# A change to a kernel

A Trainium2 kernel in raw Bass. Each change is traced through the code before it is run; then its result is given, and at the end why.

## The inputs

From the reference program:

~~~python
kernel_name = 'mk_adaln_d2_jaxref_r8_11a483'
~~~

The reference program's inputs, by name, type and shape:

~~~text
L0_attn_inputs: float32 [8, 1024, 128]
L0_attn_Wq: float32 [128, 32]
L0_attn_Wk: float32 [128, 32]
L0_attn_Wvdown: float32 [128, 32]
L0_attn_Wvup: float32 [32, 128]
L0_ffn_Wg: float32 [128, 128]
L0_ffn_bg: float32 [128]
L0_ffn_We: float32 [8, 128, 128]
L0_ffn_be: float32 [8, 128]
L0_c: float32 [8, 128]
L0_wmod: float32 [128, 768]
L1_attn_Wq: float32 [128, 128]
L1_attn_Wk: float32 [128, 128]
L1_attn_Wv: float32 [128, 128]
L1_attn_Wout: float32 [128, 128]
L1_attn_bout: float32 [128]
L1_ffn_W1: float32 [8, 512, 128]
L1_ffn_b1: float32 [8, 512]
L1_ffn_W2: float32 [8, 128, 512]
L1_ffn_b2: float32 [8, 128]
L1_c: float32 [8, 128]
L1_wmod: float32 [128, 768]
~~~

## The kernel

This version passes the check below. Parts that the changes do not touch are left out, as marked.

~~~python
import numpy as np
import concourse.bass as bass
import concourse.mybir as mybir
F32 = mybir.dt.float32
BF16 = mybir.dt.bfloat16
U32 = mybir.dt.uint32
ALU = mybir.AluOpType
ACT = mybir.ActivationFunctionType
AX = mybir.AxisListType
P = 128
B, N, C = 8, 1024, 128
T = N // P
D0 = 32
EXPERTS = 8
HEADS, DH = 16, 8
INTER = 512
KC = INTER // P
BANK = 512
HALVES = N // BANK
EPS = 1e-5
NEG = float(np.finfo(np.float32).min)
PARTS = 3
# ... lines 23 to 28 stand in the diff
GROUP = 2
GROUPS = HEADS // 2 // GROUP
SLOTS = 3
VW = DH + 1
# ... lines 33 to 37 left out
def chunks(i):
    return [(c, min(BANK, (i + 1) * P - c)) for c in range(0, (i + 1) * P, BANK)]
def blocks(i):
# ... lines 41 to 49 stand in the diff
        if 1 <= n < T + 1:
            out += [(1, ("softmax", n - 1))]
# ... lines 52 to 58 left out
def half_line(half):
    first = 4 * half
    out = [(0, ("stats", 1, half, 0)), (1, ("stats", 1, half, 1)), (1, ("apply", 1, half)), (3, ("channels", 1, half)),
           (2, ("wg", half)), (1, ("top", half, 0)), (1, ("top", half, 1)), (1, ("index", half, 0)), (1, ("index", half, 1)),
           (0, ("gating", half, 0)), (1, ("onehot", half)), (0, ("gating", half, 1)), (1, ("onehotT", half)), (1, ("over_gating", half)),
           (0, ("masks_out", half)), (3, ("masks_load", half)), (6, ("hm", first)), (1, ("hm", first + 1)), (1, ("moe_a", first))]
    for t in range(first, first + 4):
        out += [(1, ("moe_a", t))] if t > first else []
# ... lines 67 to 73 stand in the diff
             (2, ("wout_mm", 0)), (1, ("wout_mm", 1)), (1, ("stats_b", 0, 0)), (1, ("stats_b", 0, 1)), (1, ("stats_b", 1, 0)),
             (0, ("apply_b", 0)), (1, ("stats_b", 1, 1)), (1, ("apply_b", 1)), (1, ("x_wff",)), (1, ("channels_b", 0)), (1, ("ffn", 0)),
             (1, ("channels_b", 1)), (1, ("ffn", 1))]
NM_LINE = [(0, ("maxima",)), (1, ("nm_split",)), (5, ("nm",))]
# ... lines 78 to 83 stand in the diff
FRONT_FROM, WEIGHTS_FROM, BACK_FROM, LOAD_BEFORE = -2 * LEAD - 64, 90, 4, 11
WORK = {"gates": 5, "channels": 6, "g0": 9, "v0": 11, "scores": 8, "transpose_p": 6, "wg": 11, "onehotT": 4, "moe_a": 11,
        "moe": 10, "qk1": 11, "v1": 11, "nm": 1, "w2T": 6, "wff_a": 10, "wff": 12, "wout_mm": 11, "channels_b": 6, "ffn": 11}
# ... lines 87 to 98 left out
        self.at, self.start, self.behind = 0, start, behind
# ... lines 100 to 111 left out
        if held is None and all(line.done() for line in until):
# ... lines 113 to 151 left out
        self.bank, self.filled, self.by, self.emptied, self.before = bank, filled, by, emptied, before
def side_table(first, plan, last):
    table, held, counts, filled = {}, {}, {"act": 0, "dve": 0}, 0
    steps = [s for at in sorted(plan) for s in plan[at]]
    for stages, banks in ((first, 2 * BUFFERS + 1), (steps, 1), (last, 2 * BUFFERS + 1)):
        n = 0
        for stage in stages:
            by = EMPTIED_BY.get(stage[0])
            if by:
                counts[by] += 1
                filled += 1
                bank = n % banks
# ... lines 164 to 176 left out
class Engine:
    def __init__(self, e, own):
        self.e, self.own, self.count, self.waited = e, own, 0, {}
    def wait_ge(self, sem, value):
        if value > self.waited.get(sem.name, 0):
            self.waited[sem.name] = value
            self.e.wait_ge(sem, value)
    def tally(self, instruction):
        instruction.then_inc(self.own, 1)
        self.count += 1
# ... lines 187 to 196 stand in the diff
w12_in wout x_bias sums_in numer_in recip over_sums_out over_sums_in numer stats_b small_b xn_b x_wff out0 out1""".split()
def build(nc, ctx, x_in, Wq0, Wk0, Wvdown, Wvup, Wg, bg, We, be, c0, wmod0,
          Wq1, Wk1, Wv1, Wout, bout, W1, b1, W2, b2, c1, wmod1, consts, select, out):
    S = {name: ctx.enter_context(nc.semaphore(name)) for name in SEMAPHORES}
    first, plan, last = make_plan()
    side, before_steps = side_table(first, plan, last)
# ... lines 203 to 206 left out
    side_psum = ctx.enter_context(nc.psum_tensor("side_psum", [P, BANK], F32))
    buffers = [ctx.enter_context(nc.psum_tensor(f"buffer{i}", [P, 2, BANK], F32)) for i in range(BUFFERS)]
    psum = [side_psum[:, :], *(t[:, h, :] for t in buffers for h in range(2))]
    const_sb = sb("consts", [P, 2 * P + EXPERTS])
    ident, tril, iota8 = const_sb[:, 0:P], const_sb[:, P:2 * P], const_sb[:, 2 * P:]
    ident_bf = sb("ident_bf", [P, P], BF16)
    minus_half = sb("minus_half", [P, T])
    wqk0, a0 = sb("wqk0", [C, 2, D0]), sb("a0", [C, C])
    wv0 = sb("wv0", [C, C])
    wg, we = sb("wg", [C, C]), sb("we", [C, EXPERTS, C])
    bg_rows, bout_rows = sb("bg_rows", [P, C]), sb("bout_rows", [P, C])
    be3 = sb("be3", [PARTS * EXPERTS, C], BF16)
    wT1 = sb("wT1", [P, 4, P])
    b1_nat, b1T, b2_sb = sb("b1_nat", [B * KC, P]), sb("b1T", [P, B * KC]), sb("b2_sb", [B, C])
    cT = sb("cT", [C, 2, B])
    modT = sb("modT", [C, 2, 4, B])
    gate_sb = sb("gate_sb", [B, 4, C])
    gates = [sb(f"gates{i}", [P, 4, C]) for i in range(3)]
# ... lines 225 to 229 left out
    wv0b = sb("wv0b", [C, C])
    qk1_parts = [sb("q1_parts", [P, PARTS, N], BF16), sb("k1_parts", [P, PARTS, N], BF16)]
    hT0, g0 = sb("hT0", [C, N]), sb("g0", [C, N])
    rest, q1_rest = sb("rest", [P, N]), sb("q1_rest", [P, N])
    v0 = sb("v0", [P, T, C + 1])
# ... lines 235 to 237 left out
    nm0, rs0 = sb("nm0", [P, T]), sb("rs0", [P, T])
# ... lines 239 to 243 left out
    onehotT = sb("onehotT", [PARTS * EXPERTS, N], BF16)
    masks = sb("masks", [C, EXPERTS, N], BF16)
    hm = [sb(f"hm{i}", [C, EXPERTS, P]) for i in range(2)]
    q_ops = sb("q_ops", [P, SLOTS, GROUP, N], BF16)
    k_ops = sb("k_ops", [P, SLOTS, GROUP, N], BF16)
    v1 = [sb(f"v1_{i}", [P, T, HEADS, VW]) for i in range(2)]
    p_sb = [sb(f"p{i}", [P, 2, BANK]) for i in range(4)]
    mx = [sb(f"row_max{i}", [P, 2, T, HALVES]) for i in range(2)]
    nm, nm_r = sb("nm", [P, 2, T]), sb("nm_r", [P, 2, T])
# ... lines 253 to 263 left out
    wmod = [t[:, 0:6 * C].rearrange("p (j c) -> p j c", c=C) for t in (numer, over_sums)]
    w_nat = w1_sb
    gate_s = w2_sb[0:B, :].rearrange("p (j c) -> p j c", c=C)
    c_sb, c_e = (hT_b[0:B, i * 2 * C:(i + 1) * 2 * C].rearrange("p (l c) -> p l c", c=C) for i in range(2))
    wvd, wvu, wvdT = hT_b[:, 512:512 + D0], hT_b[0:D0, 640:640 + C], hT_b[0:D0, 768:768 + C]
    wqkT = xn_b[0:D0, 0:2, :]
    be_f, be_r = o_sb[0:EXPERTS, 0:C], o_sb[0:EXPERTS, C:2 * C]
# ... lines 271 to 277 stand in the diff
    def batch_row(b):
        return ident[0:B, b:b + 1].broadcast_to([B, P])
    def rows(tile):
        return tile.unsqueeze(1).broadcast_to([P, T, C])
    def two(half, part):
        return range(4 * half + 2 * part, 4 * half + 2 * part + 2)
    def halves(half):
        return slice(4 * half, 4 * half + 4), slice(half * BANK, (half + 1) * BANK)
# ... lines 286 to 292 stand in the diff
        return (S[f"{name}{half}"], 2 * b + which) if which else (S[f"{name}_attn{half}"], b + 1)
    def unit(kind, n):
        at = unit_at[kind, n]
        before = unit_order[at - BUFFERS] if at >= BUFFERS else None
# ... lines 297 to 302 stand in the diff
        e, pe = nc.tensor, Engine(nc.tensor, S["pe_own"])
        def empty(key):
            u = side[key]
            if u.before:
                pe.wait_ge(S["side_" + u.before.by], u.before.emptied)
            return psum[u.bank]
        def emptied(*key):
            u = side[key]
            pe.wait_ge(S["side_" + u.by], u.emptied)
        def four(v, weight, moving):
# ... lines 313 to 356 stand in the diff
                m = e.transpose(v[:, j * P:(j + 1) * P], xn[:, 4 * half + j, :], ident)
            m.then_inc(S["side_filled"], 1)
        def channels(b, which, half):
            v = empty(("channels", b, which, half))
            pe.wait_ge(*norm("xn", b, which, half))
            transposes(v, xn_f if which else xn_attn, half)
        def g0_stage(b, half):
            v = empty(("g0", b, half))
            emptied("channels", b, 0, half)
# ... lines 366 to 371 stand in the diff
        def scores(b, i, c):
            v = empty(("scores", b, i, c))
            at, w = chunks(i)[c]
            emptied("channels", b, 0, c)
            emptied("g0", b, i // 4)
            e.matmul(v[:, 0:w], g0[:, i * P:(i + 1) * P], hT0[:, at:at + w], start=True, stop=True).then_inc(S["side_filled"], 1)
        def transpose_p(b, i, c):
            v = empty(("transpose_p", b, i, c))
            pe.wait_ge(S["p0"], b * T + i + 1)
# ... lines 381 to 383 left out
        def times_v_a(b, i):
# ... lines 385 to 388 left out
            pe.wait_ge(S["later"], b + 1)
# ... lines 390 to 404 left out
        def onehotT_stage(b, half):
# ... lines 406 to 419 left out
        def moe(b, t):
# ... lines 421 to 424 left out
        def qk1(b, w, half):
# ... lines 426 to 428 left out
        def v1_stage(b, half):
# ... lines 430 to 475 left out
        def max_scores(n):
            pair, i, half = n // (2 * T), n // 2 % T, n % 2
            slot, of = pair // GROUP % SLOTS, pair % GROUP
# ... lines 479 to 484 left out
        def exp_scores(n):
            pair, kb, half = n // (2 * T), n // 2 % T, n % 2
            slot, of = pair // GROUP % SLOTS, pair % GROUP
# ... lines 488 to 493 left out
        def values(step):
# ... lines 495 to 502 left out
            for hh in range(2):
                for half in range(HALVES):
                    q = 32 * (2 * hh + half)
                    m = e.matmul(pv_psum[q:q + VW, :], v1[b % 2][:, kb, 2 * hp + hh, :], p_sb[(2 * step + half) % 4][:, hh, :],
# ... lines 507 to 512 stand in the diff
            if bank:
                pe.wait_ge(S["side_" + u.by], u.emptied)
# ... lines 515 to 527 left out
    def scalar_program():
        e, act = nc.scalar, Engine(nc.scalar, S["act_own"])
        def filled(*key):
            act.wait_ge(S["side_filled"], side[key].filled)
            return psum[side[key].bank]
        def four(v):
            return v.rearrange("p (t c) -> p t c", c=C)
# ... lines 535 to 554 stand in the diff
                act.wait_ge(S["side_dve"], side["wff", b - 3].emptied)
                for half in range(HALVES):
                    act.wait_ge(S[f"x2_{half}"], b - 2)
# ... lines 558 to 564 stand in the diff
                act.wait_ge(S["side_filled"], side["v1", b - 1, half].filled)
            if which == 2:
                act.wait_ge(S["hm"], b * T + 4 * half + 4)
            block, j = divmod(which, 2)
            hT = hT_f if which else hT0
            e.activation(hT[:, halves(half)[1]], v, ACT.Identity, scale=modT[:, block, 2 * j + 1, b:b + 1],
                         bias=modT[:, block, 2 * j, b:b + 1]).then_inc(S["side_act"], 1)
        def g0_stage(b, half):
# ... lines 573 to 575 left out
            e.copy(g0[:, halves(half)[1]], v).then_inc(S["side_act"], 1)
        def v0_stage(b, half):
# ... lines 578 to 580 left out
            e.copy(v0[:, halves(half)[0], 0:C], four(v)).then_inc(S["side_act"], 1)
        def scores(b, i, c):
# ... lines 583 to 587 left out
            e.copy(s0[i % 2][:, P + at:P + at + w], v[:, 0:w]).then_inc(S["side_act"], 1)
        def exp0(b, i):
            s, n = s0[i % 2], (i + 1) * P
            start = P if i == T - 1 else 0
            act.wait_ge(S["nm0"], b * T + i + 1)
            e.activation(s[:, start:P + n], s[:, start:P + n], ACT.Exp, bias=nm0[:, i:i + 1]).then_inc(S["p0"], 1)
        def transpose_p(b, i, c):
# ... lines 595 to 598 left out
            e.copy(p0T[i % 2][:, some[0]:some[-1] + 1, :].rearrange("p k q -> p (k q)"), v[:, 0:len(some) * P]).then_inc(S["side_act"], 1)
        def gating(b, half, part):
            act.wait_ge(S[f"index{half}"], 2 * b + part + 1)
# ... lines 602 to 606 left out
        def onehotT_stage(b, half):
            v, cols = filled("onehotT", b, half), halves(half)[1]
            if b:
                act.wait_ge(S["side_filled"], side["moe", b - 1, 4 * half + 3].filled)
                act.wait_ge(S[f"masks_out{half}"], 16 * b)
            e.copy(onehotT[:, cols], v.bitcast(BF16)[0:PARTS * EXPERTS, 0:BANK]).then_inc(S["side_act"], 1)
        def moe(b, t):
            v = filled("moe", b, t)
            act.wait_ge(S[f"gp{t // 4}"], b + 1)
            act.wait_ge(S[f"gexp{t // 4}"], b + 1)
# ... lines 617 to 629 stand in the diff
            e.copy(v1[b % 2][:, halves(half)[0], :, 0:DH], v.rearrange("p (t h d) -> p t h d", t=4, d=DH)).then_inc(S["side_act"], 1)
        def nm_stage(pair):
# ... lines 632 to 634 left out
            e.copy(nm_rows[pair % 2][:, :], v).then_inc(S["side_act"], 1)
        def w2T_stage(b):
# ... lines 637 to 639 left out
            e.copy(w2T[:, :, :].rearrange("p k c -> p (k c)"), v).then_inc(S["side_act"], 1)
        def channels_b(b, half):
            v = filled("channels_b", b, half)
            act.wait_ge(S["wv0"], 1)
            if b:
# ... lines 645 to 651 stand in the diff
            act.wait_ge(S["pv_done"], step - 1)
            act.wait_ge(S["exp_filled"], n + 1)
            e.activation(p_sb[n % 4][:, :, :], unit("exp", n)[0][:, :, :], ACT.Exp).then_inc(S["exp_done"], 1)
        def copy_values(pair):
            act.wait_ge(S["pv_done"], T * (pair + 1))
            act.wait_ge(S["attention_out"], 64 * pair)
# ... lines 658 to 665 stand in the diff
            if h > 1 and h % UNITS == 1:
                copy_values(h // UNITS - 1)
# ... lines 668 to 673 left out
    def vector_program():
        e, dve = nc.vector, Engine(nc.vector, S["dve_own"])
        def after(instruction):
            dve.wait_ge(dve.own, dve.tally(instruction))
# ... lines 678 to 683 left out
        e.memset(v0[:, :, C:C + 1], 1.0).then_inc(S["v0_ones"], 1)
# ... lines 685 to 698 left out
        def stats(b, which, half, part):
            if which == 0:
                dve.wait_ge(*loaded(b))
            if which == 1:
                dve.wait_ge(S["side_dve"], side["times_v", b, 4 * half + 2 * part + 1].emptied)
# ... lines 704 to 714 left out
        for half, part in ((0, 0), (0, 1), (1, 0), (1, 1)):
            stats(0, 0, half, part)
        dve.wait_ge(S["c_exp"], 1)
        after(e.tensor_scalar(c_e[:, :, :], c_e[:, :, :], 1.0, None, ALU.add))
        after(e.reciprocal(c_e[:, :, :], c_e[:, :, :]))
# ... lines 720 to 758 stand in the diff
        def times_v(b, i):
            o, x = filled("times_v", b, i), xs[b % 4]
            after(e.reciprocal(rs0[:, i:i + 1], o[:, C:C + 1]))
            e.scalar_tensor_tensor(x[:, i, :], o[:, 0:C], rs0[:, i:i + 1], x[:, i, :], ALU.mult, ALU.add).then_inc(S["side_dve"], 1)
        def wg_stage(b, half):
            v = filled("wg", b, half)
            dve.wait_ge(S["side_filled"], side["channels", b, 1, half].filled)
            e.tensor_tensor(xn_f[:, halves(half)[0], :], four(v), bg_rows[:, :].unsqueeze(1).broadcast_to([P, 4, C]), op=ALU.add).then_inc(S["side_dve"], 1)
        def top(b, half, part):
            dve.wait_ge(S["side_dve"], side["wg", b, half].emptied)
# ... lines 769 to 771 left out
        def index(b, half, part):
            dve.wait_ge(S[f"top{half}"], 2 * b + part + 1)
# ... lines 774 to 776 left out
        def onehot_stage(b, half):
# ... lines 778 to 781 left out
            if b:
                dve.wait_ge(S["side_filled"], side["onehotT", b - 1, half].filled)
# ... lines 784 to 804 left out
        def numerators(b, half):
# ... lines 806 to 809 left out
            cols = halves(half)[1]
# ... lines 811 to 823 left out
        def ffn(b, half):
            v, x, tiles = filled("ffn", b, half), xs[b % 4], halves(half)[0]
            dve.wait_ge(S["x_wff"], b + 1)
            e.tensor_tensor(x[:, tiles, :], four(v), x[:, tiles, :], op=ALU.add).then_inc(S["side_dve"], 1)
# ... lines 828 to 847 left out
    def gpsimd_program():
# ... lines 849 to 858 stand in the diff
            after(e.tensor_scalar(sm[:, 1, tiles], mv[:, tiles, 1], 1.0, EPS, ALU.mult, ALU.add))
            e.tensor_tensor(sm[:, 2, tiles], sm[:, 1, tiles], minus_half[:, tiles], op=ALU.pow).then_inc(signal, 1)
        def norm_apply(src, xn, sm, half, small, signal):
# ... lines 862 to 866 left out
        def stats(b, which, half, part):
# ... lines 868 to 870 left out
            pool.wait_ge(*norm("stats", b, which, half))
            pool.wait_ge(*(norm("xn", b, 1, half) if which == 2 else norm("xn", b - 1, 2 * which, half)))
            mv, sm = (mv_f, sm_f) if which else (mv_attn, sm_attn)
            norm_small(mv, sm, half, norm("small", b, which, half)[0])
        def apply(b, which, half):
            if b == 0:
                return
# ... lines 878 to 884 stand in the diff
            norm_apply(xs[b % 4], xn, sm, half, norm("small", b, which, half), norm("xn", b, which, half)[0])
        stats(0, 0, 0, 1)
        stats(0, 0, 1, 1)
        def gates_stage(b):
            pool.wait_ge(S["side_act"], side["gates", b].emptied)
            pool.wait_ge(S["wv0"], 1)
# ... lines 891 to 904 stand in the diff
            if b:
                pool.wait_ge(S["side_filled"], side["times_v", b - 1, T - 1].filled)
            after(e.tensor_scalar(v0_later[:, T - 2, :], v0[:, T - 1, :], 1.0, 0.0, ALU.mult, ALU.add))
# ... lines 908 to 911 left out
            m.then_inc(S["later"], 1)
        def scores(b, i, c):
            s, n = s0[i % 2], (i + 1) * P
            if c == 0 and i < T - 1:
                before = (b, i - 2) if i >= 2 else (b - 1, i + T - 2)
                if before[0] >= 0:
                    pool.wait_ge(S["side_filled"], side["transpose_p", *before, len(blocks(before[1])) - 1].filled)
# ... lines 919 to 925 stand in the diff
            if not part:
                return
            tiles = halves(half)[0]
            pool.wait_ge(S[f"top{half}"], 2 * b + 2)
            e.tensor_scalar(ngmx[:, tiles], top8[:, tiles, 0], -1.0, 0.0, ALU.mult, ALU.add).then_inc(S[f"ngmx{half}"], 1)
        def hm_stage(b, t):
            pool.wait_ge(S["side_act"], side["channels", b, 1, t // 4].emptied)
            pool.wait_ge(S[f"masks_in{t // 4}"], 16 * (b + 1))
            if (b, t) >= (0, 2):
                before = (b, t - 2) if t >= 2 else (b - 1, t + T - 2)
                if before[0] >= 0:
                    pool.wait_ge(S["side_filled"], side["moe", *before].filled)
            cols = slice(t * P, (t + 1) * P)
            e.tensor_tensor(hm[t % 2][:, :, :], masks[:, :, cols], hT_f[:, cols].unsqueeze(1).broadcast_to([C, EXPERTS, P]),
                            op=ALU.mult).then_inc(S["hm"], 1)
        def residual(b, q):
            tiles, x = halves(q)[0], xs[b % 4]
            pool.wait_ge(S["side_act"], side["moe", b, 4 * q + 3].emptied)
            after(e.tensor_tensor(xn_f[:, tiles, :], xn_f[:, tiles, :], gates[b % 3][:, 1, :].unsqueeze(1).broadcast_to([P, 4, C]), op=ALU.mult))
            e.tensor_tensor(x[:, tiles, :], x[:, tiles, :], xn_f[:, tiles, :], op=ALU.add).then_inc(S[f"x2_{q}"], 1)
# ... lines 946 to 953 left out
        def wout_stage(b):
            gate = gates[b % 3]
# ... lines 956 to 967 left out
        def numerators(b, half):
# ... lines 969 to 972 left out
            cols = halves(half)[1]
# ... lines 974 to 986 left out
        def x_wff(b):
            x = xs[b % 4]
            pool.wait_ge(S["side_dve"], side["wff", b].emptied)
            pool.wait_ge(S["xn_b"], 2 * b + 2)
            e.tensor_tensor(x[:, :, :], x[:, :, :], rows(wff[:, 1, :]), op=ALU.add).then_inc(S["x_wff"], 1)
# ... lines 992 to 1004 left out
    def sync_program():
        e, sp = nc.sync, Engine(nc.sync, None)
        def load_x(b):
            if b >= 4:
                sp.wait_ge(S[f"out{b % 2}"], 32 * ((b - 4) // 2 + 1))
            e.dma_start(xs[b % 4][:, :, :], x_in[b].rearrange("(t p) c -> p t c", p=P)).then_inc(S[f"in_x{b % 4}"], 16)
        load_x(0)
        for dst, src in ((c_sb[:, 0, :], c0), (c_sb[:, 1, :], c1), (const_sb[:, :], consts)):
# ... lines 1013 to 1022 stand in the diff
                         (b1_nat[:, :], b1.rearrange("g (k o) -> (g k) o", o=P)), (b2_sb[:, :], b2)):
            e.dma_start(dst, src).then_inc(S["in_rest"], 16)
        load_x(1)
# ... lines 1026 to 1038 stand in the diff
            sp.wait_ge(S[f"masks_in{half}"], 16 * b)
            e.dma_start(masks_dram[:, cols], onehotT[0:EXPERTS, cols]).then_inc(S[f"masks_out{half}"], 16)
        def masks_load(b, half):
            cols = halves(half)[1]
            sp.wait_ge(S[f"masks_out{half}"], 16 * (b + 1))
            if b:
# ... lines 1045 to 1059 stand in the diff
            for hh in range(2):
                at = ROW_HALF * hh + K_MAX
                dst = q_ops[at:at + PARTS, slot, of, :].rearrange("r (i q) -> r i q", q=P)
                e.dma_start(dst, nm_rows[buf][PARTS * T * hh:PARTS * T * (hh + 1), :]).then_inc(S[f"maxima{buf}"], 16)
        def values_out(pair):
            b, hp = divmod(pair, HEADS // 2)
            sp.wait_ge(S["pv_copied"], pair + 1)
            if b >= 2:
                sp.wait_ge(S["numer_in"], 16 * (b - 1))
                sp.wait_ge(S["sums_in"], 16 * (b - 1))
            for hh in range(2):
                for half in range(HALVES):
                    q = 32 * (2 * hh + half)
                    e.dma_start(attention_dram[b % 2, 2 * hp + hh, :, halves(half)[1]], o_sb[q:q + VW, :]).then_inc(S["attention_out"], 16)
        def load_w12(b):
            if b:
                sp.wait_ge(S["side_filled"], side["wff", b - 1].filled)
            sp.wait_ge(S["wT1"], 1)
            sp.wait_ge(S["gate"], 1)
            e.dma_start(w1_sb[:, :, :], W1[b].rearrange("(k o) c -> o k c", o=P)).then_inc(S["w12_in"], 16)
            e.dma_start(w2_sb[:, :], W2[b]).then_inc(S["w12_in"], 16)
        def sums_load(b):
            sp.wait_ge(S["attention_out"], 64 * (b + 1) * HEADS // 2)
# ... lines 1083 to 1096 left out
        def ffn(b, half):
            tiles = halves(half)[0]
            sp.wait_ge(S["side_dve"], side["ffn", b, half].emptied)
# ... lines 1100 to 1119 left out
        for name, *at in last:
            if name in stages:
# ... lines 1122 to 1128 stand in the diff
    gpsimd_program()
    sync_program()
# ... lines 1131 to 1148 left out
~~~

## The check

Each version is built for the chip and then run in the instruction-level simulator with its race detector on. The run must end, and the outputs must be finite and agree with the reference within bounds. A version can fail by a data race, a semaphore race, a deadlock, NaN or inf, wrong values, a read of memory that it has not written, or a refusal by the build. The simulator fills memory that was never written with NaN and refuses most reads of bytes that still belong to an earlier tile.

## Change 1, to the kernel above

~~~diff
--- before.py
+++ after.py
@@ -23,6 +23,8 @@
 Q_PART = (0, 0, 0, 1, 1, 2)
 K_PART = (0, 1, 2, 0, 1, 0)
 PRODUCTS = len(Q_PART)
+PART_RUNS = (((0, 3, 0), (3, 5, 1), (5, 6, 2)), ((0, 3, 0), (3, 5, 0), (5, 6, 0)))
+STORES = 2 * len(PART_RUNS[0])
 K_MAX = PRODUCTS * 8
 K_EXP = K_MAX + PARTS
 ROW_HALF = 64
@@ -41,9 +43,9 @@
     some = list(range(1 if i == T - 1 else 0, i + 2))
     return [some[c:c + 4] for c in range(0, len(some), 4)]
 def front_line():
-    out = [(0, ("gates",)), (0, ("stats", 0, 0, 0)), (1, ("stats", 0, 0, 1)), (1, ("stats", 0, 1, 0)), (1, ("stats", 0, 1, 1)),
+    out = [(0, ("stats", 0, 0, 0)), (1, ("stats", 0, 0, 1)), (1, ("stats", 0, 1, 0)), (1, ("stats", 0, 1, 1)),
            (0, ("apply", 0, 0)), (2, ("apply", 0, 1)), (1, ("channels", 0, 0)), (1, ("g0", 0)), (1, ("channels", 0, 1)),
-           (1, ("g0", 1)), (1, ("v0", 0)), (1, ("v0", 1)), (0, ("later",))]
+           (1, ("g0", 1)), (1, ("gates",)), (1, ("v0", 0)), (1, ("v0", 1)), (0, ("later",))]
     for n in range(T + 3):
         if 2 <= n < T + 2:
             out += [(1, ("transpose_p", n - 2, c)) for c in range(len(blocks(n - 2)))]
@@ -67,7 +69,7 @@
         out += [(1, ("moe", t))] + ([(0, ("hm", t + 2))] if t < first + 2 else [])
     out += [(1, ("residual", half)), (2, ("stats", 2, half, 0)), (1, ("stats", 2, half, 1)), (1, ("apply", 2, half)), (3, ("channels", 2, half))]
     for w in range(2):
-        out += [(2 - w, ("qk1", w, half))] + ([(0, ("parts", w))] if half else [])
+        out += [(2 - w, ("qk1", w, half)), (0, ("parts", w, half))]
     return out + [(1, ("v1", half))]
 WEIGHTS_LINE = [(0, ("load_w12",)), (5, ("wout",)), (0, ("w2T",)), (2, ("wff_a",)), (1, ("wff",)), (1, ("x_bias",))]
 BACK_LINE = [(0, ("sums_load",)), (5, ("sums",)), (2, ("sums_out",)), (3, ("sums_in",)), (5, ("numerators", 0)), (1, ("numerators", 1)),
@@ -78,6 +80,7 @@
 EMPTIED_BY = {"gates": "act", "channels": "act", "g0": "act", "v0": "act", "scores": "act", "transpose_p": "act",
               "times_v": "dve", "wg": "dve", "onehotT": "act", "moe": "act", "qk1": "act", "v1": "act",
               "w2T": "act", "wff": "dve", "wout_mm": "dve", "channels_b": "act", "ffn": "dve", "nm": "act"}
+ZERO_TEST_ON_DVE = 2
 ON_DVE = {"stats", "softmax", "times_v", "wg", "top", "index", "onehot", "over_gating", "wff", "wout_mm", "stats_b", "ffn", "maxima"}
 ON_ACT = {"exp0", "gating"} | {name for name, by in EMPTIED_BY.items() if by == "act"} - {"nm"}
 SPLIT_FROM = 4
@@ -187,10 +190,10 @@
         return self.count
 SEMAPHORES = """pe_own act_own dve_own pool_own
 in_c in_first in_rest in_x0 in_x1 in_x2 in_x3 be3_in
-c_exp c_silu c_transposed cT mod_mm mod gate_mm gate wvd_transposed wvdT wv0_mm wv0 wqk_transposed wqkT a0_mm a0 w_transposed wT1 b1_transposed b1T
+c_exp c_silu c_transposed cT mod_mm0 mod_mm1 mod gate_mm gate wvd_transposed wvdT wv0_mm wv0 wqk_transposed wqkT a0_mm a0 w_transposed wT1 b1_transposed b1T
 half_ready v0_ones v1_ones pv_zero be_split operands_set ident_bf
 side_filled side_act side_dve
-wv0b stats0 stats1 small0 small1 xn0 xn1 stats_attn0 stats_attn1 small_attn0 small_attn1 xn_attn0 xn_attn1 split later masked nm0 p0 top0 top1 ngmx0 ngmx1 index0 index1 onehot0 onehot1
+wv0b stats0 stats1 small0 small1 xn0 xn1 stats_attn0 stats_attn1 small_attn0 small_attn1 xn_attn0 xn_attn1 split0_0 split0_1 split1_0 split1_1 later masked nm0 p0 top0 top1 ngmx0 ngmx1 index0 index1 onehot0 onehot1
 masks_out0 masks_out1 masks_in0 masks_in1 hm gexp0 gexp1 gp0 gp1 x2_0 x2_1 parts0 parts1
 max_filled max_done exp_filled exp_done pv_done pv_copied attention_out operands0 operands1 operands2
 nm nm_split maxima0 maxima1
@@ -271,7 +274,7 @@
     be_parts = o_sb[0:EXPERTS, 2 * C:2 * C + PARTS * C // 2].bitcast(BF16).rearrange("p (r c) -> p r c", c=C)
     wff = sb("wff", [C, 2, C])
     woutb, boutb = sb("woutb", [C, C]), sb("boutb", [P, C])
-    products_dram = nc.dram_tensor("products", [2, 2, HEADS, PRODUCTS, DH, N], BF16, kind="Internal").ap()
+    products_dram = nc.dram_tensor("products", [2, 2, PRODUCTS, HEADS * DH, N], BF16, kind="Internal").ap()
     masks_dram = nc.dram_tensor("masks_rows", [EXPERTS, N], BF16, kind="Internal").ap()
     attention_dram = nc.dram_tensor("attention", [2, HEADS, VW, N], F32, kind="Internal").ap()
     over_sums_dram = nc.dram_tensor("over_sums_rows", [HEADS, N], F32, kind="Internal").ap()
@@ -286,7 +289,7 @@
     def loaded(b):
         return S[f"in_x{b % 4}"], 16 * (b // 4 + 1)
     def operands(g):
-        return S[f"operands{g % SLOTS}"], 4 * 16 * (g // SLOTS + 1)
+        return S[f"operands{g % SLOTS}"], 4 * GROUP * 16 * (g // SLOTS + 1)
     def maxima_in(pair):
         return S[f"maxima{pair % 2}"], 2 * 16 * (pair // 2 + 1)
     def norm(name, b, which, half):
@@ -297,6 +300,19 @@
         return buffers[at % BUFFERS], before
     def qk1_rest(w):
         return xn_f[:, :, :].rearrange("p t c -> p (t c)") if w else q1_rest
+    def store_parts(queue, b, w, half):
+        cols = halves(half)[1]
+        for r0, r1, part in PART_RUNS[w]:
+            src = qk1_parts[w][:, part:part + r1 - r0, cols] if w else qk1_parts[w][:, part:part + 1, cols].broadcast_to([P, r1 - r0, BANK])
+            dst = products_dram[b % 2, w, r0:r1, :, cols].rearrange("r p n -> p r n")
+            queue.dma_start(dst, src).then_inc(S[f"parts{w}"], 16)
+    def fetch_operands(queue, g, w):
+        b, slot, p0 = g // GROUPS, g % SLOTS, (g % GROUPS) * GROUP
+        for of in range(GROUP):
+            for hh in range(2):
+                head = DH * (2 * (p0 + of) + hh)
+                queue.dma_start((q_ops, k_ops)[w][rows_of(hh, K_MAX), slot, of, :],
+                                products_dram[b % 2, w, :, head:head + DH, :]).then_inc(S[f"operands{slot}"], 16)
     def rows_of(hh, count):
         return slice(ROW_HALF * hh, ROW_HALF * hh + count)
     def tensor_program():
@@ -313,44 +329,45 @@
             for j in range(4):
                 m = e.matmul(v[:, j * C:(j + 1) * C], weight(j), moving, start=True, stop=True)
             m.then_inc(S["side_filled"], 1)
+        mod_view = psum[5][:, 0:2 * 4 * B].rearrange("p (l j b) -> p l j b", l=2, j=4)
+        def modulations(l):
+            for j, six in enumerate((0, 1, 3, 4)):
+                m = e.matmul(mod_view[:, l, j, :], wmod[l][:, six, :], cT[:, l, :], start=True, stop=True)
+            m.then_inc(S[f"mod_mm{l}"], 1)
         pe.wait_ge(S["c_silu"], 1)
         pe.wait_ge(S["in_c"], 48)
         for j in range(2):
-            m = e.transpose(psum[0][:, j * B:(j + 1) * B], c_e[:, j, :], ident[0:B, 0:B])
+            m = e.transpose(psum[6][:, j * B:(j + 1) * B], c_e[:, j, :], ident[0:B, 0:B])
         m.then_inc(S["c_transposed"], 1)
         pe.wait_ge(S["cT"], 1)
-        pe.wait_ge(S["in_first"], 64)
-        mod_view = psum[1][:, 0:2 * 4 * B].rearrange("p (l j b) -> p l j b", l=2, j=4)
-        for l in range(2):
-            for j, six in enumerate((0, 1, 3, 4)):
-                m = e.matmul(mod_view[:, l, j, :], wmod[l][:, six, :], cT[:, l, :], start=True, stop=True)
-        m.then_inc(S["mod_mm"], 1)
-        gate_view = psum[2][0:B, :].rearrange("p (j c) -> p j c", c=C)
-        for l in range(2):
-            for j, six in enumerate((2, 5)):
-                m = e.matmul(gate_view[:, 2 * l + j, :], cT[:, l, :], wmod[l][:, six, :], start=True, stop=True)
-        m.then_inc(S["gate_mm"], 1)
-        e.transpose(psum[3][0:D0, 0:C], wvd[:, :], ident).then_inc(S["wvd_transposed"], 1)
-        pe.wait_ge(S["wvdT"], 1)
-        e.matmul(psum[4][:, 0:C], wvdT[:, :], wvu[:, :], start=True, stop=True).then_inc(S["wv0_mm"], 1)
-        pe.wait_ge(S["in_rest"], 13 * 16)
-        for j in range(2):
-            m = e.transpose(psum[3][0:D0, j * C:(j + 1) * C], wqk0[:, j, :], ident)
-        m.then_inc(S["wqk_transposed"], 1)
-        for j in range(4):
-            m = e.transpose(psum[5][:, j * P:(j + 1) * P], w_nat[:, j, :], ident)
-        m.then_inc(S["w_transposed"], 1)
-        e.transpose(psum[6][:, 0:B * KC], b1_nat[:, :], ident[0:B * KC, 0:B * KC]).then_inc(S["b1_transposed"], 1)
-        pe.wait_ge(S["wqkT"], 1)
-        pe.wait_ge(S["wv0"], 1)
-        e.matmul(psum[4][:, 0:C], wqkT[:, 0, :], wqkT[:, 1, :], start=True, stop=True).then_inc(S["a0_mm"], 1)
-        pe.wait_ge(S["mod"], 1)
-        pe.wait_ge(S["gate"], 1)
-        pe.wait_ge(S["wT1"], 1)
-        pe.wait_ge(S["b1T"], 1)
-        pe.wait_ge(S["a0"], 1)
+        pe.wait_ge(S["in_first"], 96)
+        modulations(0)
+        def weights():
+            for j in range(2):
+                m = e.transpose(psum[6][0:D0, j * C:(j + 1) * C], wqk0[:, j, :], ident)
+            m.then_inc(S["wqk_transposed"], 1)
+            e.transpose(psum[6][0:D0, 2 * C:3 * C], wvd[:, :], ident).then_inc(S["wvd_transposed"], 1)
+            gate_view = psum[4][0:B, :].rearrange("p (j c) -> p j c", c=C)
+            for l in range(2):
+                for j, six in enumerate((2, 5)):
+                    m = e.matmul(gate_view[:, 2 * l + j, :], cT[:, l, :], wmod[l][:, six, :], start=True, stop=True)
+            m.then_inc(S["gate_mm"], 1)
+            pe.wait_ge(S["wqkT"], 1)
+            e.matmul(psum[2][:, 0:C], wqkT[:, 0, :], wqkT[:, 1, :], start=True, stop=True).then_inc(S["a0_mm"], 1)
+            pe.wait_ge(S["wvdT"], 1)
+            e.matmul(psum[3][:, 0:C], wvdT[:, :], wvu[:, :], start=True, stop=True).then_inc(S["wv0_mm"], 1)
+            modulations(1)
+            pe.wait_ge(S["in_rest"], 11 * 16)
+            e.transpose(psum[3][:, C:C + B * KC], b1_nat[:, :], ident[0:B * KC, 0:B * KC]).then_inc(S["b1_transposed"], 1)
+            for j in range(4):
+                m = e.transpose(psum[6][:, j * P:(j + 1) * P], w_nat[:, j, :], ident)
+            m.then_inc(S["w_transposed"], 1)
+            pe.wait_ge(S["a0"], 1)
+            pe.wait_ge(S["wv0"], 1)
+            pe.wait_ge(S["b1T"], 1)
         def gates_stage(b):
             v = empty(("gates", b))
+            pe.wait_ge(S["gate"], 1)
             e.matmul(v, batch_row(b), gate_sb[:, :, :].rearrange("p j c -> p (j c)"), start=True, stop=True).then_inc(S["side_filled"], 1)
         def transposes(v, xn, half):
             for j in range(4):
@@ -366,6 +383,8 @@
             e.matmul(v, a0[:, :], hT0[:, halves(half)[1]], start=True, stop=True).then_inc(S["side_filled"], 1)
         def v0_stage(b, half):
             v = empty(("v0", b, half))
+            pe.wait_ge(S["mod"], 2)
+            pe.wait_ge(S["wT1"], 1)
             emptied("channels", b, 0, half)
             pe.wait_ge(S["wv0b"], b + 1)
             four(v, lambda j: hT0[:, (4 * half + j) * P:(4 * half + j + 1) * P], wv0b[:, :])
@@ -507,6 +526,8 @@
                                  start=kb == 0, stop=kb == T - 1)
             m.then_inc(S["pv_done"], 1)
         for name, *at in first:
+            if (name, *at) == ("g0", 0, 0):
+                weights()
             if name in stages:
                 stages[name](*at)
         for bank, u in before_steps.items():
@@ -535,20 +556,21 @@
         act.wait_ge(S["in_c"], 48)
         e.activation(c_e[:, :, :], c_sb[:, :, :], ACT.Exp, scale=-1.0).then_inc(S["c_exp"], 1)
         act.wait_ge(S["c_transposed"], 1)
-        e.copy(cT[:, :, :], psum[0][:, 0:2 * B].rearrange("p (l b) -> p l b", b=B)).then_inc(S["cT"], 1)
-        act.wait_ge(S["wvd_transposed"], 1)
-        e.copy(wvdT[:, :], psum[3][0:D0, 0:C]).then_inc(S["wvdT"], 1)
-        act.wait_ge(S["wv0_mm"], 1)
-        e.copy(wv0[:, :], psum[4][:, 0:C]).then_inc(S["wv0"], 1)
-        act.wait_ge(S["wqk_transposed"], 1)
-        e.copy(wqkT[:, :, :], psum[3][0:D0, 0:2 * C].rearrange("p (j c) -> p j c", c=C)).then_inc(S["wqkT"], 1)
-        act.wait_ge(S["w_transposed"], 1)
-        e.mul(wT1[:, 0:2, :], psum[5][:, 0:2 * P].rearrange("p (j h) -> p j h", h=P), DH ** -0.25)
-        e.copy(wT1[:, 2:4, :], psum[5][:, 2 * P:].rearrange("p (j h) -> p j h", h=P)).then_inc(S["wT1"], 1)
-        act.wait_ge(S["b1_transposed"], 1)
-        e.copy(b1T[:, :], psum[6][:, 0:B * KC]).then_inc(S["b1T"], 1)
-        act.wait_ge(S["a0_mm"], 1)
-        e.mul(a0[:, :], psum[4][:, 0:C], D0 ** -0.5).then_inc(S["a0"], 1)
+        e.copy(cT[:, :, :], psum[6][:, 0:2 * B].rearrange("p (l b) -> p l b", b=B)).then_inc(S["cT"], 1)
+        def weights():
+            act.wait_ge(S["wqk_transposed"], 1)
+            e.copy(wqkT[:, :, :], psum[6][0:D0, 0:2 * C].rearrange("p (j c) -> p j c", c=C)).then_inc(S["wqkT"], 1)
+            act.wait_ge(S["wvd_transposed"], 1)
+            e.copy(wvdT[:, :], psum[6][0:D0, 2 * C:3 * C]).then_inc(S["wvdT"], 1)
+            act.wait_ge(S["a0_mm"], 1)
+            e.mul(a0[:, :], psum[2][:, 0:C], D0 ** -0.5).then_inc(S["a0"], 1)
+            act.wait_ge(S["wv0_mm"], 1)
+            e.copy(wv0[:, :], psum[3][:, 0:C]).then_inc(S["wv0"], 1)
+            act.wait_ge(S["b1_transposed"], 1)
+            e.copy(b1T[:, :], psum[3][:, C:C + B * KC]).then_inc(S["b1T"], 1)
+            act.wait_ge(S["w_transposed"], 1)
+            e.mul(wT1[:, 0:2, :], psum[6][:, 0:2 * P].rearrange("p (j h) -> p j h", h=P), DH ** -0.25)
+            e.copy(wT1[:, 2:4, :], psum[6][:, 2 * P:].rearrange("p (j h) -> p j h", h=P)).then_inc(S["wT1"], 1)
         def gates_stage(b):
             v = filled("gates", b)
             if b >= 3:
@@ -558,7 +580,7 @@
             e.copy(gates[b % 3][:, :, :].rearrange("p j c -> p (j c)"), v).then_inc(S["side_act"], 1)
         def channels(b, which, half):
             v = filled("channels", b, which, half)
-            act.wait_ge(S["mod"], 1)
+            act.wait_ge(S["mod"], 1 + which // 2)
             if which == 0 and b:
                 act.wait_ge(S["side_filled"], side["scores", b - 1, T - 1, 1].filled)
             if which == 1 and b:
@@ -617,13 +639,17 @@
             e.activation(xn_f[:, t, :], v[:, 0:C], ACT.Relu, scale=gp[:, t:t + 1]).then_inc(S["side_act"], 1)
         def qk1(b, w, half):
             v, cols = filled("qk1", b, w, half), halves(half)[1]
-            act.wait_ge(S[f"parts{w}"], 16 * PRODUCTS * b)
+            act.wait_ge(S[f"parts{w}"], 16 * STORES * b)
             e.copy(qk1_parts[w][:, 0, cols], v)
             if w:
                 act.wait_ge(S["side_filled"], side["channels", b, 2, half].filled)
             else:
-                act.wait_ge(S["split"], 2 * b - 1)
+                act.wait_ge(S[f"split0_{half}"], b)
             e.copy(qk1_rest(w)[:, cols], v).then_inc(S["side_act"], 1)
+        def parts(b, w, half):
+            if (b, w) == (0, 1):
+                act.wait_ge(S[f"split1_{half}"], 1)
+                store_parts(e, b, w, half)
         def v1_stage(b, half):
             v = filled("v1", b, half)
             act.wait_ge(S["pv_done"], (b - 1) * PERIOD)
@@ -645,7 +671,7 @@
                 act.wait_ge(S["side_filled"], side["ffn", b - 1, 1].filled)
             e.activation(hT_b[:, halves(half)[1]], v, ACT.Identity, scale=modT[:, 1, 3, b:b + 1], bias=modT[:, 1, 2, b:b + 1]).then_inc(S["side_act"], 1)
         stages = {"gates": gates_stage, "channels": channels, "g0": g0_stage, "v0": v0_stage, "scores": scores, "exp0": exp0,
-                  "transpose_p": transpose_p, "gating": gating, "onehotT": onehotT_stage, "moe": moe, "qk1": qk1, "v1": v1_stage,
+                  "transpose_p": transpose_p, "gating": gating, "onehotT": onehotT_stage, "moe": moe, "qk1": qk1, "parts": parts, "v1": v1_stage,
                   "nm": nm_stage, "w2T": w2T_stage, "channels_b": channels_b}
         def exps(n):
             step = n // 2
@@ -658,8 +684,13 @@
             act.wait_ge(S["be3_in"], PARTS * 16)
             e.copy(o_sb[:, :], pv_psum[:, :]).then_inc(S["pv_copied"], 1)
         for name, *at in first:
+            if (name, *at) == ("g0", 0, 0):
+                weights()
             if name in stages:
                 stages[name](*at)
+        act.wait_ge(S["operands_set"], 2)
+        act.wait_ge(S["parts1"], 16 * STORES)
+        fetch_operands(e, 0, 1)
         for h in range(-2 * LEAD, PAIRS * UNITS + 2):
             if 0 <= h < PAIRS * UNITS:
                 exps(h)
@@ -720,39 +751,45 @@
         e.tensor_tensor(c_e[:, :, :], c_e[:, :, :], c_sb[:, :, :], op=ALU.mult).then_inc(S["c_silu"], 1)
         apply(0, 0, 0)
         apply(0, 0, 1)
+        mod_view = psum[5][:, 0:2 * 4 * B].rearrange("p (l j b) -> p l j b", l=2, j=4)
+        def modulations(l):
+            dve.wait_ge(S[f"mod_mm{l}"], 1)
+            e.tensor_copy(modT[:, l, 0::2, :], mod_view[:, l, 0::2, :])
+            e.tensor_scalar(modT[:, l, 1::2, :], mod_view[:, l, 1::2, :], 1.0, None, ALU.add).then_inc(S["mod"], 1)
+        modulations(0)
         e.tensor_copy(ident_bf[:, :], ident).then_inc(S["ident_bf"], 1)
-        dve.wait_ge(S["mod_mm"], 1)
-        mod_view = psum[1][:, 0:2 * 4 * B].rearrange("p (l j b) -> p l j b", l=2, j=4)
-        e.tensor_copy(modT[:, :, 0::2, :], mod_view[:, :, 0::2, :])
-        e.tensor_scalar(modT[:, :, 1::2, :], mod_view[:, :, 1::2, :], 1.0, None, ALU.add).then_inc(S["mod"], 1)
         dve.wait_ge(S["gate_mm"], 1)
-        gate_view = psum[2][0:B, :].rearrange("p (j c) -> p j c", c=C)
+        gate_view = psum[4][0:B, :].rearrange("p (j c) -> p j c", c=C)
         flat, sign2 = gate_sb[:, :, :].rearrange("p j c -> p (j c)"), gate_s.rearrange("p j c -> p (j c)")
         e.tensor_scalar(gate_s, gate_view, 0.0, 2.0, ALU.is_ge, ALU.mult)
         after(e.tensor_copy(gate_sb[:, :, :], gate_view))
         after(e.scalar_tensor_tensor(flat, sign2, -1.0, flat, ALU.add, ALU.mult))
         after(e.tensor_scalar(flat, flat, 0.25, None, ALU.max))
         e.scalar_tensor_tensor(flat, sign2, -1.0, flat, ALU.add, ALU.mult).then_inc(S["gate"], 1)
+        modulations(1)
         e.memset(pv_psum[:, :], 0.0).then_inc(S["pv_zero"], 1)
         for v in v1:
             e.memset(v[:, :, :, DH:VW], 1.0).then_inc(S["v1_ones"], 1)
-        dve.wait_ge(S["in_rest"], 13 * 16)
+        dve.wait_ge(S["in_rest"], 11 * 16)
         after(e.tensor_copy(be_parts[:, 0, :], be_f[:, :]))
         after(e.tensor_tensor(be_r[:, :], be_f[:, :], be_parts[:, 0, :], op=ALU.subtract))
         after(e.tensor_copy(be_parts[:, 1, :], be_r[:, :]))
         e.tensor_tensor(be_parts[:, 2, :], be_r[:, :], be_parts[:, 1, :], op=ALU.subtract).then_inc(S["be_split"], 1)
-        def split(parts, r, rows_):
-            after(e.tensor_tensor(r[0:rows_, :], r[0:rows_, :], parts[0:rows_, 0, :], op=ALU.subtract))
-            after(e.tensor_scalar(parts[0:rows_, 1, :], r[0:rows_, :], 1.0, 0.0, ALU.mult, ALU.add))
-            e.tensor_tensor(parts[0:rows_, 2, :], r[0:rows_, :], parts[0:rows_, 1, :], op=ALU.subtract).then_inc(S["split"], 1)
-        def parts(b, w):
+        for hh in range(2):
+            e.memset(k_ops[ROW_HALF * hh + 32:ROW_HALF * (hh + 1), :, :, :], 1.0).then_inc(S["operands_set"], 1)
+        def parts(b, w, half):
             if b:
                 return
-            dve.wait_ge(S["side_act"], side["qk1", b, w, 1].emptied)
-            split(qk1_parts[w], qk1_rest(w), P)
+            dve.wait_ge(S["side_act"], side["qk1", b, w, half].emptied)
+            p, r = qk1_parts[w][:, :, halves(half)[1]], qk1_rest(w)[:, halves(half)[1]]
+            after(e.tensor_tensor(r, r, p[:, 0, :], op=ALU.subtract))
+            after(e.tensor_copy(p[:, 1, :], r))
+            e.tensor_tensor(p[:, 2, :], r, p[:, 1, :], op=ALU.subtract).then_inc(S[f"split{w}_{half}"], 1)
         def softmax(b, i):
             s, n = s0[i % 2], (i + 1) * P
             dve.wait_ge(S["masked"], b * T + i + 1)
+            if b < ZERO_TEST_ON_DVE:
+                after(e.tensor_scalar(rest[:, 0:n], s[:, P:P + n], 0.0, NEG, ALU.is_equal, ALU.mult))
             after(e.tensor_tensor_reduce(out=s[:, P:P + n], in0=s[:, P:P + n], in1=rest[:, 0:n], scale=1.0, scalar=NEG,
                                          op0=ALU.add, op1=ALU.max, accum_out=mx0[:, i:i + 1]))
             e.tensor_scalar(nm0[:, i:i + 1], mx0[:, i:i + 1], -1.0, None, ALU.mult).then_inc(S["nm0"], 1)
@@ -849,10 +886,6 @@
         e, pool = nc.gpsimd, Engine(nc.gpsimd, S["pool_own"])
         def after(instruction):
             pool.wait_ge(pool.own, pool.tally(instruction))
-        for hh in range(2):
-            after(e.memset(k_ops[ROW_HALF * hh + 32:ROW_HALF * (hh + 1), :, :, :], 1.0))
-        e.memset(nm_r[:, :, :], 0.0).then_inc(S["operands_set"], 1)
-        pool.wait_ge(S["operands_set"], 1)
         def norm_small(mv, sm, half, signal):
             tiles = halves(half)[0]
             e.tensor_scalar(sm[:, 0, tiles], mv[:, tiles, 0], -1.0, 0.0, ALU.mult, ALU.add)
@@ -878,7 +911,7 @@
             if which == 0:
                 pool.wait_ge(S["side_filled"], side["channels", b - 1, 0, half].filled)
             if which == 1:
-                pool.wait_ge(S["split"], 2 * b)
+                pool.wait_ge(S[f"split1_{half}"], b)
             if which == 2:
                 pool.wait_ge(S[f"x2_{half}"], b + 1)
             xn, sm = (xn_f, sm_f) if which else (xn_attn, sm_attn)
@@ -891,14 +924,14 @@
             if b:
                 pool.wait_ge(S["side_filled"], side["v0", b - 1, 1].filled)
             e.tensor_tensor(wv0b[:, :], wv0[:, :], gates[b % 3][:, 0, :], op=ALU.mult).then_inc(S["wv0b"], 1)
-        def split(parts, r, rows_):
-            after(e.tensor_tensor(r[0:rows_, :], r[0:rows_, :], parts[0:rows_, 0, :], op=ALU.subtract))
-            after(e.tensor_scalar(parts[0:rows_, 1, :], r[0:rows_, :], 1.0, 0.0, ALU.mult, ALU.add))
-            e.tensor_tensor(parts[0:rows_, 2, :], r[0:rows_, :], parts[0:rows_, 1, :], op=ALU.subtract).then_inc(S["split"], 1)
-        def parts(b, w):
-            if b:
-                pool.wait_ge(S["side_act"], side["qk1", b, w, 1].emptied)
-                split(qk1_parts[w], qk1_rest(w), P)
+        def parts(b, w, half):
+            if b == 0:
+                return
+            pool.wait_ge(S["side_act"], side["qk1", b, w, half].emptied)
+            p, r = qk1_parts[w][:, :, halves(half)[1]], qk1_rest(w)[:, halves(half)[1]]
+            after(e.tensor_tensor(r, r, p[:, 0, :], op=ALU.subtract))
+            after(e.tensor_scalar(p[:, 1, :], r, 1.0, 0.0, ALU.mult, ALU.add))
+            e.tensor_tensor(p[:, 2, :], r, p[:, 1, :], op=ALU.subtract).then_inc(S[f"split{w}_{half}"], 1)
         def later(b):
             pool.wait_ge(S["side_act"], side["v0", b, 1].emptied)
             pool.wait_ge(S["v0_ones"], 1)
@@ -919,7 +952,11 @@
                 e.memset(s[:, 0:P], NEG)
             if c == len(chunks(i)) - 1:
                 pool.wait_ge(S["side_act"], side["scores", b, i, c].emptied)
-                after(e.tensor_tensor(s[:, n:n + P], s[:, n:n + P], tril, op=ALU.mult))
+                m = e.tensor_tensor(s[:, n:n + P], s[:, n:n + P], tril, op=ALU.mult)
+                if b < ZERO_TEST_ON_DVE:
+                    m.then_inc(S["masked"], 1)
+                    return
+                after(m)
                 pool.wait_ge(S["nm0"], b * T + i)
                 e.tensor_scalar(rest[:, 0:n], s[:, P:P + n], 0.0, NEG, ALU.is_equal, ALU.mult).then_inc(S["masked"], 1)
         def top(b, half, part):
@@ -1013,10 +1050,9 @@
             e.dma_start(dst, src).then_inc(S["in_c"], 16)
         for dst, src in ((wmod[0][:, :, :], wmod0.rearrange("k (j c) -> k j c", c=C)),
                          (wmod[1][:, :, :], wmod1.rearrange("k (j c) -> k j c", c=C)),
-                         (wvd[:, :], Wvdown), (wvu[:, :], Wvup)):
+                         (wvd[:, :], Wvdown), (wvu[:, :], Wvup), (wqk0[:, 0, :], Wq0), (wqk0[:, 1, :], Wk0)):
             e.dma_start(dst, src).then_inc(S["in_first"], 16)
-        for dst, src in ((wqk0[:, 0, :], Wq0), (wqk0[:, 1, :], Wk0),
-                         (wg[:, :], Wg), (bg_rows[:, :], bg.partition_broadcast(P)),
+        for dst, src in ((wg[:, :], Wg), (bg_rows[:, :], bg.partition_broadcast(P)),
                          (we[:, :, :], We.rearrange("e c f -> c e f")), (be_f[:, :], be),
                          (w_nat[:, 0, :], Wq1), (w_nat[:, 1, :], Wk1), (w_nat[:, 2, :], Wv1), (w_nat[:, 3, :], Wout),
                          (bout_rows[:, :], bout.partition_broadcast(P)),
@@ -1026,13 +1062,14 @@
         sp.wait_ge(S["be_split"], 1)
         for j in range(PARTS):
             e.dma_start(be3[j * EXPERTS:(j + 1) * EXPERTS, :], be_parts[:, j, :]).then_inc(S["be3_in"], 16)
-        def parts(b, w):
-            sp.wait_ge(S["split"], 2 * b + w + 1)
+        def parts(b, w, half):
+            if (b, w) == (0, 1):
+                return
+            sp.wait_ge(S[f"split{w}_{half}"], b + 1)
             if b >= 2:
                 for g in range((b - 1) * GROUPS - GROUPS, (b - 1) * GROUPS):
                     sp.wait_ge(*operands(g))
-            for r, part in enumerate((Q_PART, K_PART)[w]):
-                e.dma_start(products_dram[b % 2, w, :, r, :, :], qk1_parts[w][:, part, :]).then_inc(S[f"parts{w}"], 16)
+            store_parts(e, b, w, half)
         def masks_out(b, half):
             cols = halves(half)[1]
             sp.wait_ge(S["side_act"], side["onehotT", b, half].emptied)
@@ -1045,15 +1082,12 @@
                 sp.wait_ge(S["hm"], (b - 1) * T + 4 * half + 4)
             e.dma_start(masks[:, :, cols], masks_dram[:, cols].unsqueeze(0).broadcast_to([C, EXPERTS, BANK])).then_inc(S[f"masks_in{half}"], 16)
         def load_operands(g):
-            b, slot, p0 = g // GROUPS, g % SLOTS, (g % GROUPS) * GROUP
-            sp.wait_ge(S["operands_set"], 1)
+            sp.wait_ge(S["operands_set"], 2)
             if g >= SLOTS:
                 sp.wait_ge(S["exp_filled"], 2 * T * GROUP * (g - SLOTS + 1))
-            for w, ops in enumerate((q_ops, k_ops)):
-                sp.wait_ge(S[f"parts{w}"], 16 * PRODUCTS * (b + 1))
-                for hh in range(2):
-                    src = products_dram[b % 2, w].rearrange("(p k) r d n -> k (r d) p n", k=2)[hh, :, p0:p0 + GROUP, :]
-                    e.dma_start(ops[rows_of(hh, K_MAX), slot, :, :], src).then_inc(S[f"operands{slot}"], 16)
+            for w in range(2 if g else 1):
+                sp.wait_ge(S[f"parts{w}"], 16 * STORES * (g // GROUPS + 1))
+                fetch_operands(e, g, w)
         def nm_stage(pair):
             buf, slot, of = pair % 2, pair // GROUP % SLOTS, pair % GROUP
             sp.wait_ge(S["side_act"], side["nm", pair].emptied)
@@ -1122,7 +1156,7 @@
                 stages[name](*at)
         for half in range(2):
             sp.wait_ge(S[f"out{half}"], 32 * (B // 2))
-            sp.wait_ge(S[f"parts{half}"], 16 * PRODUCTS * B)
+            sp.wait_ge(S[f"parts{half}"], 16 * STORES * B)
     tensor_program()
     scalar_program()
     vector_program()
~~~

### Trace

1. The diff, in order.
- PART_RUNS and STORES = 2*3 = 6 are new.
- `gates` moves after `g0 1`. `parts` now runs per half.
- ZERO_TEST_ON_DVE = 2 is new.
- mod_mm splits into mod_mm0 and mod_mm1. Split becomes split{w}_{half}.
- products_dram is relaid as [2,2,6,128,N].
- `operands(g)` counts 4*GROUP*16 = 128. store_parts and fetch_operands are new.
- The PE, ACT and DVE weight preparation is moved to banks 6, 5, 4, 2 and 3, in a `weights()` run before `("g0",0,0)`.
- qk1 waits change. ACT stores (0,1) and fetches g=0, w=1.
- DVE takes the k_ops memsets and the zero test. Pool loses the k_ops and nm_r memsets.
- SP moves wqk0 to in_first and changes its parts and operand loads.

2. Load counts. in_first carries wmod twice, wvd, wvu and wqk0 twice: 6*16 = 96, the awaited value. in_rest had 13 loads and loses two, leaving 11*16, which both PE and DVE await. They agree.

3. Stores. For w=0 the runs give parts 0,0,0,1,1,2 = Q_PART. For w=1 they give 0,1,2, then 0,1, then 0 = K_PART. Source and destination are both [128, r, 512]; a repeated source is allowed, and each destination element is named once. Three DMAs per half make 96 per batch and w, matching `16 * STORES`.

4. Fetches. The source is [6,8,1024] and the destination [48,1024]: 48 rows in (r d) order, as `head:head+DH` selects. Are unequal ranks accepted? The unchanged maxima load pairs a [3,8,128] destination with a [24,128] source, so the builder takes that form. There are four DMAs per w and eight per g: 128, equal to `operands(g)`. For g=0, SP issues w=0 (64) and ACT w=1 (64). A later group on slot 0 is held by `exp_filled`, so no count mixes.

5. parts1 has two issuers. At b=0 ACT issues 6*16 = 96. At b=1 SP stores only after split1_{half} reaches 2. Pool makes that second increment after ACT's qk1(1,1,half), which itself awaited parts1 >= 96. The increments are therefore ordered. The middle trip b=4 awaits 384 before reuse, and the final wait is 96*8 = 768.

6. The xn_f scratch. qk1_rest(1) for one half is exactly tiles 4*half to 4*half+3. Pool's apply waits `split1_{half} >= b` before it overwrites that half, so the old wait over both halves is not needed. q1_rest is held by `split0_{half} >= b`. The handover from DVE at b=0 to Pool at b=1 goes through the ACT copy.

7. The zero test. For b<2, Pool increments `masked` on the tril multiply; DVE waits for it, writes `rest` inside `after`, then reduces. At b=2, i=0 Pool waits `nm0 >= 16`, which covers every earlier DVE read of rest. The column range n to n+P is the diagonal block in the P-shifted buffer, so the mask precedes the test.

8. Operands. DVE sets rows 32..63 and 96..127 of k_ops to one, two increments; both SP and ACT wait for 2 before rows 0..47 and 64..111 are loaded. The nm_r memset is removed. The lines of nm_split that would write nm_r are left out, so that read cannot be judged.

9. Deadlock at the start. PE `weights()` follows channels(0,0,0), which needs DVE's apply, issued before DVE waits on mod_mm0. ACT channels needs mod >= 1, from DVE modulations(0). DVE then waits gate_mm, which PE issues before any ACT wait in `weights()`. PE waits wqkT and wvdT, and ACT produces both after transposes already issued. No cycle appears. ACT's closing wait on parts1 needs both b=0 halves in `first`; make_plan is left out.

10. Bank 5. PE modulations(1) writes l=1 in the bank where DVE reads l=0. Is anything ordering them? ACT's channels(0,0,0) waits `S["mod"]` >= 1, ACT then copies wqkT, and PE waits wqkT before modulations(1). The DVE read is finished, so this pair is ordered.

11. Ring banks. Assuming `first` starts in front-line order, the seven banks run channels 0, g0 1, channels 2, g0 3, gates 4, v0 5 and 6. PE waits a0, wv0 and b1T before 2 and 3; `gate` before 4; `mod` 2 and wT1 before 5 and 6. Reuse by stages is covered.

12. Bank 6 inside `weights()`. PE issues two wqk transposes into `psum[6][0:D0, 0:2C]` and increments wqk_transposed. The very next PE instruction is `e.transpose(psum[6][0:D0, 2 * C:3 * C], wvd[:, :], ident)`. ACT, on wqk_transposed, runs `e.copy(wqkT[:, :, :], psum[6][0:D0, 0:2 * C]...)`. PE waits for wqkT only after the gate matmuls. So a TensorE write and a ScalarE read of bank 6, partitions 0 to 31, have no order. The columns are disjoint. The Trainium skill's PSUM page says disjoint columns do not help: any two engines on one bank and quadrant at once raise PSUM_COLLISION, and colliding reads return wrong data.

13. Bank 3 has the same shape. `wv0_mm` releases ACT's `e.copy(wv0[:, :], psum[3][:, 0:C])`. PE goes on to modulations(1), in_rest, and the b1 transpose into `psum[3][:, C:C + B * KC]`; `pe.wait_ge(S["wv0"], 1)` comes after it. All four quadrants are read and written with no wait between. The old code put b1 in bank 6 and waited wvdT before reusing bank 3, so both overlaps are new.

14. The remaining w transposes into bank 6 follow PE's waits on wqkT and wvdT, so both readers are done. modulations(1) is released before DVE reads l=1, and bank 5 is next written after `mod` 2. Both hold.

15. Weighing. The bank 6 pair is met first, at start-up, and is unordered on every schedule; bank 3 follows. Bytes never overlap, so the outcome hangs on whether the race detector works by bank; by bytes alone the version would likely pass. The nm_r read stays open. The forecast is a data race in the form of a PSUM bank conflict.

Verdict before the run: it fails with a data race (chance of passing: 45 in 100).

### Result

The version failed with a data race.

~~~text
PsumBankConflict: PSUM bank conflict (core 0): Activation READ(buffer2) and the earlier PE WRITE(buffer2) both use PSUM bank 7, partitions 0-31, and nothing orders them: the earlier instruction is PE instruction #13 and engine Activation is only synchronized with PE instructions through #12.
Prior Instruction I-66 :  PE Matmult out=[dt.float32@buffer2_set+768:[[1024, 32], [1, 128]]] in=[dt.float32@consts_set:[[264, 128], [1, 128]], dt.float32@hT_b_set+512:[[1024, 128], [1, 32]]] start_tensor_calc=True stop_tensor_calc=True is_transpose=True tile_size=(128, 32) tile_position=(0, 0)  update:S[wvd_transposed]++1
Current Instruction I-11594 : ACT TensorCopy wait:S[wqk_transposed]>=1 out=[dt.float32@xn_b_set:[[1024, 32], [1, 256]]] in=[dt.float32@buffer2_set+512:[[1024, 32], [1, 256]]]  update:S[wqkT]++1
~~~

## Trying a fix

Step 12 found it: the write is I-66, PE #13; the read is I-11594, ordered only through #12. Waiting for `wvd_transposed` before the `wqkT` copy covers #13 without holding PE. Step 13's bank 3 pair needs `wv0` awaited before the `b1_nat` transpose.

~~~diff
--- before.py
+++ after.py
@@ -359,4 +359,5 @@
             modulations(1)
             pe.wait_ge(S["in_rest"], 11 * 16)
+            pe.wait_ge(S["wv0"], 1)
             e.transpose(psum[3][:, C:C + B * KC], b1_nat[:, :], ident[0:B * KC, 0:B * KC]).then_inc(S["b1_transposed"], 1)
             for j in range(4):
@@ -364,5 +365,4 @@
             m.then_inc(S["w_transposed"], 1)
             pe.wait_ge(S["a0"], 1)
-            pe.wait_ge(S["wv0"], 1)
             pe.wait_ge(S["b1T"], 1)
         def gates_stage(b):
@@ -560,6 +560,6 @@
         def weights():
             act.wait_ge(S["wqk_transposed"], 1)
+            act.wait_ge(S["wvd_transposed"], 1)
             e.copy(wqkT[:, :, :], psum[6][0:D0, 0:2 * C].rearrange("p (j c) -> p j c", c=C)).then_inc(S["wqkT"], 1)
-            act.wait_ge(S["wvd_transposed"], 1)
             e.copy(wvdT[:, :], psum[6][0:D0, 2 * C:3 * C]).then_inc(S["wvdT"], 1)
             act.wait_ge(S["a0_mm"], 1)
~~~

Both bank 6 transposes now precede ACT's first read, and PE's next write there follows `wqkT` and `wvdT`. In bank 3 the `wv0` read ends before the b1 transpose. No cycle arises: PE issues the wvd transpose before it awaits `wqkT`, and all that `wv0` needs before it awaits `wv0`. No count changes. What remains is a hidden second fault, above all the removed `nm_r` memset, whose readers are left out; a pass is likelier. Chance of passing: 82 in 100.

The patched version passed the check.

The run confirms that waiting for `wvd_transposed` orders the bank 6 pair, and no further fault was reported; the patched version was not run on a chip. The patch cures the fault by order. It gives up the overlap of ACT's `wqkT` copy with the wvd transpose. Three transposes in `weights()` write that bank before this copy, two of `wqk0` and one of `wvd`, where the try says both; and ACT's first read of the bank is the earlier `cT` copy, so the first read meant there is the first in `weights()`. The moved `wv0` wait, which gives up the overlap with the b1 transpose, follows the same rule, but no run tested it alone.

## Why change 1 failed

The rule that decides the case, from the Trainium skill's PSUM page, goes by bank and 32-partition quadrant, so disjoint columns do not excuse a TensorE write beside a ScalarE read. Before the change PE waited for `wvdT` before it reused `psum[3]` for `wqk0`, and during the set-up b1 had `psum[6]` to itself.

On trn2 an overlap raises PSUM_COLLISION and colliding reads mostly return wrong data. The code permits the overlap; whether timing produces it was not run.

The trace in hindsight. The forecast was right. Step 12 decided it and names the reported pair exactly: its bank 6 is `psum[6]`, the second half of `buffer2`, which the message calls PSUM bank 7. Step 1 is wrong in a detail that does not bear on the result: only PE and ACT have a `weights()`, DVE does its part in line, and PE runs the `c_e` transposes and `modulations(0)` before it.

Step 13's second fault was not reached by the first run but follows from the same rule. The patched version mends both, so its pass does not show what the check would have said of bank 3 alone.

The message settles step 15's doubt: between two engines in PSUM the detector works by bank and partitions. Steps 8, 9 and 11 rested on left-out lines. The patch touches neither the missing `nm_r` memset, nor ACT's closing wait on `parts1`, nor the order of `first`, and the patched version passed. In this check, then, the missing memset caused no failure and the start did not deadlock; the order assumed in step 11 was not itself shown.

To carry over. When several results share one PSUM bank and quadrant, check that each access by one engine is ordered against every access by another engine, directly or through other waits, even where the columns are disjoint. Either the reader also waits for the later write, or the writer waits for the reader first.
